# A change to a kernel

A Trainium2 kernel in raw Bass for eight cores. Each change is traced through the code before it is run; then its result is given, and at the end why.

## The inputs

From the reference program:

~~~python
kernel_name = 'mk_adaln_d1_jaxref_1024_f83685'
def setup_inputs(seed: int = 0):
    np.random.seed(seed)
    _w = jnp.asarray
    def _L0_attn_setup():
        import jax, jax.numpy as jnp
        import numpy as np
        B, S, D_IN = (4, 2048, 1024)
        D_Q = D_K = D_V = 1024
        key = jax.random.key(seed)
        ks = jax.random.split(key, 6)
        s = lambda d: 1.0 / np.sqrt(d)
        return {'x': jax.random.normal(ks[0], (B, S, D_IN), dtype=jnp.float32), 'Wk': jax.random.normal(ks[1], (D_K, D_IN), dtype=jnp.float32) * s(D_IN), 'Wq': jax.random.normal(ks[2], (D_Q, D_IN), dtype=jnp.float32) * s(D_IN), 'Wv': jax.random.normal(ks[3], (D_V, D_IN), dtype=jnp.float32) * s(D_IN), 'Wa': jax.random.normal(ks[4], (D_Q, D_K), dtype=jnp.float32) * s(D_K), 'Wb': jax.random.normal(ks[5], (D_V, D_V), dtype=jnp.float32) * s(D_V)}
    _L0_attn_in = _L0_attn_setup()
    def _L0_ffn_setup():
        import jax, jax.numpy as jnp
        import numpy as np
        BITS = 8
        LORA_RANK = 16
        LORA_ALPHA = 32
        SCALING = LORA_ALPHA / LORA_RANK
        def fake_quant_weight(w, bits=BITS):
            qmax = 2.0 ** (bits - 1) - 1
            scale = jnp.max(jnp.abs(w)) / qmax
            wq = jnp.clip(jnp.round(w / scale), -qmax - 1, qmax) * scale
            return w + jax.lax.stop_gradient(wq - w)
        def qat_lora_linear(x, W, b, A, B):
            Wq = fake_quant_weight(W)
            base = jnp.einsum('bsi,oi->bso', x, Wq) + b
            lora = jnp.einsum('bsr,or->bso', jnp.einsum('bsi,ri->bsr', x, A), B)
            return base + SCALING * lora
        key = jax.random.key(seed)
        ks = jax.random.split(key, 9)
        d, f = (1024, 4096)
        s_in = 1.0 / np.sqrt(d)
        s_ff = 1.0 / np.sqrt(f)
        return {'hidden_states': jax.random.normal(ks[0], (4, 2048, d), jnp.float32), 'W_fc': jax.random.normal(ks[1], (f, d), jnp.float32) * s_in, 'b_fc': jnp.zeros((f,), jnp.float32), 'A_fc': jax.random.normal(ks[2], (LORA_RANK, d), jnp.float32) * s_in, 'B_fc': jnp.zeros((f, LORA_RANK), jnp.float32), 'W_proj': jax.random.normal(ks[3], (d, f), jnp.float32) * s_ff, 'b_proj': jnp.zeros((d,), jnp.float32), 'A_proj': jax.random.normal(ks[4], (LORA_RANK, f), jnp.float32) * s_ff, 'B_proj': jnp.zeros((d, LORA_RANK), jnp.float32)}
    _L0_ffn_in = _L0_ffn_setup()
    _L0_c = _w((lambda *s: np.random.randn(*s).astype(np.float32) * 0.05)(4, 1024))
    _L0_wmod = _w((lambda *s: np.random.randn(*s).astype(np.float32) * 0.05)(1024, 6 * 1024) * (1024 ** -0.5))
    _d = {
        "L0_attn_x": _L0_attn_in["x"],
        "L0_attn_Wk": _L0_attn_in["Wk"],
        "L0_attn_Wq": _L0_attn_in["Wq"],
        "L0_attn_Wv": _L0_attn_in["Wv"],
        "L0_attn_Wa": _L0_attn_in["Wa"],
        "L0_attn_Wb": _L0_attn_in["Wb"],
        "L0_ffn_W_fc": _L0_ffn_in["W_fc"],
        "L0_ffn_b_fc": _L0_ffn_in["b_fc"],
        "L0_ffn_A_fc": _L0_ffn_in["A_fc"],
        "L0_ffn_B_fc": _L0_ffn_in["B_fc"],
        "L0_ffn_W_proj": _L0_ffn_in["W_proj"],
        "L0_ffn_b_proj": _L0_ffn_in["b_proj"],
        "L0_ffn_A_proj": _L0_ffn_in["A_proj"],
        "L0_ffn_B_proj": _L0_ffn_in["B_proj"],
        "L0_c": _L0_c,
        "L0_wmod": _L0_wmod,
    }
    _x0 = _d["L0_attn_x"]
    _d["L0_attn_x"] = jax.random.normal(jax.random.fold_in(jax.random.key(seed), 1), (4, 4096, 1024), dtype=_x0.dtype)
    del _x0
    return _d
~~~

## The kernel

This version passes the check below. Parts that the changes do not touch are left out, as marked.

~~~python
import numpy as np
import ml_dtypes
import concourse.bass as bass
import concourse.mybir as mybir
from concourse.bass_utils import run_bass_kernel_spmd
from concourse.alu_op_type import AluOpType as OP
from contextlib import ExitStack
F32 = mybir.dt.float32
BF16 = mybir.dt.bfloat16
I8 = mybir.dt.int8
AF = mybir.ActivationFunctionType
AX = mybir.AxisListType
S, OWN, D, FF, R = 4096, 2048, 1024, 4096, 16
NCH = 8
NQT = 16
NKT = 32
MAGIC = 12582912.0
SEG = ("sa", "ca", "ga", "sb", "cb", "gb")
SEG_COL = {"sa": 0, "ca": 1, "ga": 2, "sb": 3, "cb": 4, "gb": 5}
MACS = [4, 4, 4, 4, 4, 4, 4, 4] + [0] * 8
AMAX_A = [0, 0, 4, 4, 4, 4, 4, 4, 4] + [0] * 7
AMAX_B = [0, 0, 3, 3, 3, 3, 3, 3, 4] + [0] * 7
AMAX_C = [0, 0, 2, 2, 2, 2, 2, 2, 2] + [0] * 7
QUANT_A = [0] * 10 + [5, 5, 5, 5, 5, 5]
QUANT_B = [0] * 9 + [7, 5, 5, 5, 5, 5, 2]
I_FIN = 9
N_EARLY = 6
NQO = 8
LOADS = []
FREED = []
SLOT = []
RING0 = (0, 1, 2, 3, 10, 11, 12, 13, 4, 5, 6, 7)
RING1 = (4, 5, 6, 7, 0, 1, 2, 3)
def _stage(kind, k, sem, count, slot):
    LOADS.append((kind, k))
    FREED.append((sem, count))
    SLOT.append(slot)
def _wm(k, slot):
    _stage("wm", k, "mac", k + 1, slot)
def _x(k, slot):
    _stage("x", k, "xnp" if k % 2 else "xn", k // 2 + 1, slot)
# ... lines 42 to 54 left out
N_X = len(LOADS)
# ... lines 56 to 61 left out
N_START = len(LOADS)
RING = (0, 1, 2, 3, 8, 9)
_n = {"wm": 24, "am": 0, "qz": 0}
def _fill(kind, count):
    for _ in range(count):
        k = _n[kind]
        sem = {"wm": "mac", "am": "amx", "qz": "qz2"}[kind]
        _stage(kind, k, sem, k + 1, RING[(len(LOADS) - N_START) % 6])
        _n[kind] = k + 1
N_IT, N_FRONT = [], []
# ... lines 72 to 81 left out
PLACE = {what: n for n, what in enumerate(LOADS)}
BEFORE, USES = [], []
# ... lines 84 to 87 left out
SEMS = (
# ... lines 89 to 94 left out
    "trA", "trB", "tAe", "tBe", "pv", "ahv", "aht", "ahe", "op", "x1v", "ln2",
    "xr", "xr15", "x1t", "x1s0", "x1s1", "x1s2", "x1s3",
    "gmx", "gcp", "amx", "amr", "amst", "amg", "fin", "lora", "qz1", "qz2",
    "qf0", "qf1", "qf2", "qf3", "qf4", "qf5", "qf6", "qf7", "qp0", "qp1", "qp2", "qp3", "qp4", "qp5", "qp6", "qp7",
    "std2", "rs2", "wf0", "wf1", "wf2", "wf3", "wf4", "wf5", "wf6", "wf7",
    "wp0", "wp1", "wp2", "wp3", "gbl", "gbs", "fx0", "fx1", "fx2", "fx3", "fxn", "ftr", "fh2",
    "l1mm", "l1e", "fc", "gelu", "l2mm", "l2e", "pj", "pjm", "rl0", "rl1", "radd",
    "outv", "outd0", "outd1",
)
def build():
    nc = bass.Bass("TRN2", target_bir_lowering=False, dynamic_dma_scratch_size=4096)
    def dram(name, shape, dt, kind):
        return nc.dram_tensor(name, shape, dt, kind=kind).ap()
    def din(name, shape, dt=F32):
        return dram(name, shape, dt, "ExternalInput")
    x_in = din("x_in", [S, D])
    ccol_in = din("ccol_in", [128, 8])
    wmod_in = din("wmod_in", [D, 6 * D])
    wk_in = din("wk_in", [D, D])
    wq_in = din("wq_in", [D, D])
    wv_in = din("wv_in", [8, 128, 1024])
    wa_in = din("wa_in", [D, D])
    wbT_in = din("wbT_in", [D, D])
    wfcT_in = din("wfcT_in", [D, FF])
    wpjT_in = din("wpjT_in", [FF, D])
    bfc_in = din("bfc_in", [128, 32])
    bpj_in = din("bpj_in", [1, D])
    lora_in = din("lora_in", [4, 128, 1024])
    idb_in = din("idb_in", [128, 128], BF16)
    out_hbm = dram("out", [OWN, D], F32, "ExternalOutput")
    x1_hbm = dram("x1_sc", [OWN, D], F32, "Internal")
    q_hbm = dram("q_sc", [NQT, 128, D], BF16, "Internal")
    wfq_hbm = dram("wfq_sc", [D, FF], I8, "Internal")
    wpq_hbm = dram("wpq_sc", [FF, D], I8, "Internal")
    gb_hbm = dram("gb_sc", [1, D], F32, "Internal")
    am_hbm = dram("am_sc", [128, 2], F32, "Internal")
    es = ExitStack()
    def sb(name, cols, dt=F32):
        return es.enter_context(nc.sbuf_tensor(name, [128, cols], dt))
    KF = sb("KF", 32768, BF16)
    VT = sb("VT", 32768, BF16)
    R2 = sb("R2", 8192, BF16)
    R1 = sb("R1", 8192, BF16)
    R3 = sb("R3", 8192, BF16)
    ST = sb("ST", 4096)
    XR = sb("XR", 1024)
    MA = sb("MA", 2048)
    BC = sb("BC", 2304)
    QS = sb("QS", 2048, BF16)
    idb = sb("idb", 128, BF16)
    ones = sb("ones", 128)
    epsc = sb("epsc", 1)
    ccol = sb("ccol", 8)
    scol = sb("scol", 8)
    sab = sb("sab", 8, BF16)
    qadd = sb("qadd", 8)
    bfc = sb("bfc", 32)
    cols = {n: sb(n + "_col", 8) for n in ("sa", "ca", "sb", "cb")}
    bst = sb("bst", 24)
    mv = sb("mv", 64)
    std1 = sb("std1", 32)
    rstd1 = sb("rstd1", 32)
    nmr1 = sb("nmr1", 32)
    mv2 = sb("mv2", 32)
    std2 = sb("std2", 16)
    rstd2 = sb("rstd2", 16)
    mcol = sb("mcol", 16)
    lcol = sb("lcol", 16)
    amt = sb("amt", 64)
    amr = sb("amr", 2)
    amg = sb("amg", 2)
    inv = sb("inv", 2)
    inv2 = sb("inv2", 2)
    qsc = sb("qsc", 2)
    def stg(n):
        t = SLOT[n]
        if t < 4:
            return ST[:, t * 1024:(t + 1) * 1024]
        if t < 8:
            return R2[:, (t - 4) * 2048:(t - 3) * 2048].bitcast(F32)
        if t < 10:
            return R3[:, (t - 8) * 2048:(t - 7) * 2048].bitcast(F32)
        return VT[:, 8192 + (t - 10) * 2048:8192 + (t - 9) * 2048].bitcast(F32)
# ... lines 178 to 180 left out
    m_sb, wvb = R1[:], R1[:]
    alphaA, alphaB, alphaT = R2[:, 0:2048], R2[:, 2048:4096], R2[:, 4096:8192]
    acc = [MA[:, 0:1024], MA[:, 1024:2048]]
    ga_bc = BC[:, 0:1024]
    amb = MA[:, 1536:1792]
    ah = BC[:, 1024:1536].bitcast(BF16)
    ahT = BC[:, 1536:2048].bitcast(BF16)
    qout = [MA[:, j * 256:(j + 1) * 256].bitcast(I8) for j in range(4)] + [
        R3[:, 4096 + j * 512:4096 + (j + 1) * 512].bitcast(I8) for j in range(4)]
    afc = BC[:, 0:512].bitcast(BF16)
    bfcB = BC[:, 512:1024].bitcast(BF16)
    apj = BC[:, 2048:2304].bitcast(BF16)
    bpjB = MA[:, 1024:1536].bitcast(BF16)
    l1 = MA[:, 1536:1792].bitcast(BF16)
    l2 = MA[:, 1792:2048].bitcast(BF16)
    hid_tiles = [R2, R1]
    gbs_bc, gbb_bc = ST[:, 2048:3072], ST[:, 3072:4096]
    res = [MA[:, 0:1024], XR[:]]
    tmp = BC[:, 1024:1536]
    def hid(oc):
        return hid_tiles[oc // 16][:, (oc % 16) * 512:(oc % 16 + 1) * 512]
    def q_bank(n):
        return n % 4 if n < 24 else 4 + n % 2
    def res_rows(t):
        return MA[:, 0:1024] if t == 15 else XR[:]
    def head_bank(t):
        return BTA if t == 14 else BTB
    def proj_bank(t):
        return 0 if t == 14 else BO
    def fx_tile(kt):
        if kt in (2, 3):
            return R3[:, kt * 2048:(kt + 1) * 2048].bitcast(F32)
        return ST[:, (kt % 2) * 1024:(kt % 2 + 1) * 1024]
    def fx_sem(kt):
        return "fx%d" % (kt if kt < 4 else kt % 2)
    def ff_bank(kt):
        return 2 + kt % 2 if kt < 4 else BTA + kt % 2
    def tokens_after(n):
        if n < 8:
            return 8 + n // 2 if n % 2 == 1 else None
        return n + 4 if n < 24 else None
    def qblock(b):
        return R3[:, (b % 2) * 4096:(b % 2 + 1) * 4096]
    def h2(tb):
        return R3[:, (tb % 2) * 4096:(tb % 2 + 1) * 4096]
    def kf(half, ic, t0, n):
        o = half * 16384 + ic * 2048 + t0
        return KF[:, o:o + n]
    def kf_tile(kt):
        half, t0 = kt // 16, (kt % 16) * 128
        return KF[:, half * 16384:(half + 1) * 16384].rearrange(
            "p (i t) -> p i t", i=8)[:, :, t0:t0 + 128]
    PS = es.enter_context(nc.psum_tensor("PS", [128, 4096], F32))
    def bank(b):
        return PS[:, b * 512:(b + 1) * 512]
    def bankT(b):
        return PS[:, b * 512:(b + 1) * 512].bitcast(BF16)
    pE = PS[:, 0:2048]
    pO = PS[:, 2048:3072]
    BO, BTA, BTB = 4, 6, 7
    COL_BANK = {0: 4, 1: 5, 3: 7, 4: 7}
    sm = {n: es.enter_context(nc.semaphore("s_" + n)) for n in SEMS}
    def st_wait(e, n):
        e.wait_ge(sm["st%d" % SLOT[n]], 16 * USES[n])
    def seg_src(k):
        seg, kc = SEG[k // 8], k % 8
        c0 = SEG_COL[seg] * 1024
        return wmod_in[kc * 128:(kc + 1) * 128, c0:c0 + 1024]
    def w_src(k):
        if k < 32:
            ic, fq = k // 4, k % 4
            return wfcT_in[ic * 128:(ic + 1) * 128, fq * 1024:(fq + 1) * 1024]
        return wpjT_in[(k - 32) * 128:(k - 31) * 128, :]
    def w_dst(k):
        if k < 32:
            ic, fq = k // 4, k % 4
            return wfq_hbm[ic * 128:(ic + 1) * 128, fq * 1024:(fq + 1) * 1024]
        return wpq_hbm[(k - 32) * 128:(k - 31) * 128, :]
    def src_of(kind, k):
        if kind == "wm":
            return seg_src(k)
        if kind == "x":
            return x_in[k * 128:(k + 1) * 128, :]
        if kind in ("am", "qz"):
            return w_src(k)
        if kind == "wv":
            return wv_in[k]
        w = {"wa": wa_in, "wq": wq_in, "wk": wk_in, "wb": wbT_in}[kind]
        return w[k * 128:(k + 1) * 128, :]
    def qstore_sem(k):
        return "q%s%d" % ("f" if k < 32 else "p", k % NQO)
    def qstore_count(k):
        return sum(1 for j in range(0 if k < 32 else 32, k + 1) if j % NQO == k % NQO)
    def all_stored(e, ks):
        for j in range(NQO):
            e.wait_ge(sm[qstore_sem(max(k for k in ks if k % NQO == j))],
                      16 * qstore_count(max(k for k in ks if k % NQO == j)))
    with nc.Block() as blk:
        @blk.sync
        def _(e):
            e.dma_start(out=ccol[:], in_=ccol_in).then_inc(sm["ld0"], 16)
            e.dma_start(out=idb[:], in_=idb_in).then_inc(sm["ld0"], 16)
            e.dma_start(out=bfc[:], in_=bfc_in).then_inc(sm["ld0"], 16)
            def load(n):
                if BEFORE[n] is not None:
                    e.wait_ge(sm[FREED[BEFORE[n]][0]], FREED[BEFORE[n]][1])
                if SLOT[n] in (8, 9) and BEFORE[n] is None:
                    e.wait_ge(sm["vmm"], 16)
                e.dma_start(out=stg(n), in_=src_of(*LOADS[n])
                            ).then_inc(sm["st%d" % SLOT[n]], 16)
# ... lines 291 to 311 left out
            def fx_load(kt):
                if kt >= 4:
                    e.wait_ge(sm["fxn"], kt - 3 if kt < 6 else kt - 1)
                e.dma_start(out=fx_tile(kt), in_=x1_hbm[kt * 128:(kt + 1) * 128, :]
                            ).then_inc(sm[fx_sem(kt)], 16)
# ... lines 317 to 348 left out
        def _(e):
            e.memset(ones[:], 1.0)
            e.memset(epsc[:], 1e-5).then_inc(sm["kset"], 1)
            def cast(kind, c, dst):
                n = PLACE[(kind, c)]
                st_wait(e, n)
                e.tensor_copy(out=dst[:, c * 1024:(c + 1) * 1024], in_=stg(n)
                              ).then_inc(sm[kind], 1)
# ... lines 357 to 367 left out
            def quant_store(k):
                e.wait_ge(sm["qz2"], k + 1)
                e.dma_start(out=w_dst(k), in_=qout[k % NQO]).then_inc(sm[qstore_sem(k)], 16)
            qk = 0
            for i in range(NQT + 1):
# ... lines 373 to 376 left out
                if i == 10:
                    e.wait_ge(sm["gbst"], 16)
                    e.dma_start(out=afc, in_=lora_in[0]).then_inc(sm["lora"], 16)
                if i == 11:
                    e.dma_start(out=bfcB, in_=lora_in[1]).then_inc(sm["lora"], 16)
# ... lines 382 to 391 left out
                if i == I_FIN:
# ... lines 393 to 395 left out
                    e.dma_start(out=amb, in_=am_hbm.rearrange("p m -> (p m)")[None, :]
                                .to_broadcast([128, 256])).then_inc(sm["amg"], 16)
                if i == NQT:
                    all_stored(e, range(64))
# ... lines 400 to 423 left out
            for kt in range(16):
                s = kt % 2
                e.wait_ge(sm["rl%d" % s], 16 * (kt // 2 + 1))
                e.tensor_tensor(out=res[s], in0=res[s], in1=gbb_bc, op=OP.add
                                ).then_inc(sm["radd"], 1)
                if kt >= 1:
                    e.wait_ge(sm["outv"], 2 * kt)
# ... lines 431 to 439 left out
        def _(e):
            def mac(k):
# ... lines 442 to 444 left out
                if kc == 0:
# ... lines 446 to 449 left out
                    e.tensor_scalar(out=acc[seg % 2], in0=stg(n), scalar1=scol[:, 0:1],
                                    scalar2=None, op0=OP.mult).then_inc(sm["mac"], 1)
                else:
                    e.wait_ge(sm["mac"], k)
# ... lines 454 to 456 left out
            def col_evict(seg):
                e.wait_ge(sm["mpe"], seg + 1)
                e.tensor_scalar(out=cols[SEG[seg]][:], in0=bank(COL_BANK[seg])[:, 0:8],
                                scalar1=1.0 if SEG[seg] in ("ca", "cb") else 0.0,
                                scalar2=None, op0=OP.add).then_inc(sm["mev"], 1)
            def gate_evict(seg, nself):
                e.wait_ge(sm["gcp"], nself)
                e.scalar_tensor_tensor(out=acc[seg % 2], in0=ga_bc, scalar=-1.0, in1=ga_bc,
                                       op0=OP.mult, op1=OP.max).then_inc(sm["gmx"], 1)
                e.tensor_scalar(out=ga_bc, in0=ga_bc, scalar1=0.0, scalar2=2.0, op0=OP.is_ge,
                                op1=OP.mult)
                e.wait_ge(sm["gmx"], 2 * nself - 1)
                e.tensor_scalar(out=acc[seg % 2], in0=acc[seg % 2], scalar1=0.25, scalar2=None, op0=OP.max
                                ).then_inc(sm["gmx"], 1)
                e.wait_ge(sm["gmx"], 2 * nself)
                e.scalar_tensor_tensor(out=ga_bc, in0=ga_bc, scalar=-1.0, in1=acc[seg % 2],
                                       op0=OP.add, op1=OP.mult).then_inc(sm["mev"], 1)
            def ln_stats(k):
                n = PLACE[("x", k)]
                st_wait(e, n)
                o = (k % 2) * 12
                e.bn_stats(out=bst[:, o:o + 6], in_=stg(n)[:, 0:512])
                e.bn_stats(out=bst[:, o + 6:o + 12], in_=stg(n)[:, 512:1024]
                           ).then_inc(sm["bns"], 1)
                e.wait_ge(sm["bns"], k + 1)
                e.bn_aggr(out=mv[:, 2 * k:2 * k + 2], in_=bst[:, o:o + 12]).then_inc(sm["lnv"], 1)
            def ln_apply(k):
                n = PLACE[("x", k)]
                e.wait_ge(sm["lstd"], k + 1)
                e.reciprocal(out=rstd1[:, k:k + 1], in_=std1[:, k:k + 1]).then_inc(sm["rstd"], 1)
                e.wait_ge(sm["rstd"], k + 1)
                if k % 2 == 1:
# ... lines 489 to 499 left out
            def query_weight():
                e.wait_ge(sm["cmm"], 1)
                e.wait_ge(sm["mev"], 2)
                for ic in range(8):
                    e.tensor_scalar(out=m_sb[:, ic * 1024:(ic + 1) * 1024],
                                    in0=m_sb[:, ic * 1024:(ic + 1) * 1024],
                                    scalar1=cols["ca"][:, ic:ic + 1], scalar2=None, op0=OP.mult
                                    ).then_inc(sm["msc"], 1)
                e.tensor_tensor(out=qadd[:], in0=bank(4)[:, 0:8], in1=cols["ca"][:], op=OP.mult
                                ).then_inc(sm["qad"], 1)
# ... lines 510 to 531 left out
            def amax(k):
                n = PLACE[("am", k)]
                st_wait(e, n)
                e.tensor_reduce(out=amt[:, k:k + 1], in_=stg(n), axis=AX.X, op=OP.max,
                                apply_absolute_value=True).then_inc(sm["amx"], 1)
            def quant1(k):
                n = PLACE[("qz", k)]
                st_wait(e, n)
                e.tensor_scalar(out=stg(n), in0=stg(n), scalar1=inv[:, k // 32:k // 32 + 1],
                                scalar2=MAGIC, op0=OP.mult, op1=OP.add).then_inc(sm["qz1"], 1)
            def scales():
                e.wait_ge(sm["amx"], 64)
                for m in range(2):
                    e.tensor_reduce(out=amr[:, m:m + 1], in_=amt[:, m * 32:(m + 1) * 32],
                                    axis=AX.X, op=OP.max).then_inc(sm["amr"], 1)
            def scales2():
                e.wait_ge(sm["amg"], 16)
                e.tensor_reduce(out=amg[:], in_=amb.rearrange("p (q m) -> p m q", m=2),
                                axis=AX.X, op=OP.max).then_inc(sm["fin"], 1)
                e.wait_ge(sm["fin"], 1)
                e.reciprocal(out=inv2[:], in_=amg[:]).then_inc(sm["fin"], 1)
                e.tensor_scalar(out=qsc[:], in0=amg[:], scalar1=1.0 / 127.0, scalar2=None,
                                op0=OP.mult).then_inc(sm["fin"], 1)
# ... lines 555 to 560 left out
            def head_scale(t):
                e.wait_ge(sm["aht"], t + 1)
                for ic in range(8):
                    i_ = e.tensor_scalar(out=ahT[:, ic * 128:(ic + 1) * 128],
                                         in0=bankT(head_bank(t))[:, ic * 128:(ic + 1) * 128],
                                         scalar1=cols["ca"][:, ic:ic + 1],
                                         scalar2=cols["sa"][:, ic:ic + 1],
                                         op0=OP.mult, op1=OP.add)
                i_.then_inc(sm["ahe"], 1)
            def residual(t):
                rows = res_rows(t)
                if t == 15:
                    e.wait_ge(sm["xr15"], 16)
                else:
                    e.wait_ge(sm["xr"], 16 * (t + 1))
                for vc in range(2):
                    e.wait_ge(sm["op"], 2 * t + vc + 1)
                    e.tensor_tensor(out=rows[:, vc * 512:(vc + 1) * 512],
                                    in0=bank(proj_bank(t) + vc),
                                    in1=rows[:, vc * 512:(vc + 1) * 512], op=OP.add
                                    ).then_inc(sm["x1v"], 1)
                e.wait_ge(sm["x1v"], 2 * t + 2)
                e.bn_stats(out=bst[:, 0:6], in_=rows[:, 0:512])
                e.bn_stats(out=bst[:, 6:12], in_=rows[:, 512:1024]).then_inc(sm["bns"], 1)
                e.wait_ge(sm["bns"], 33 + t)
                e.bn_aggr(out=mv2[:, 2 * t:2 * t + 2], in_=bst[:, 0:12]).then_inc(sm["ln2"], 1)
            def sums(t):
                c, m = (t % 2) * 8, (t % 2) * 8
                e.wait_ge(sm["expB"], t + 1)
                e.scalar_tensor_tensor(out=lcol[:, c + 2:c + 3], in0=lcol[:, c:c + 1],
                                       scalar=mcol[:, m + 4:m + 5], in1=lcol[:, c + 1:c + 2],
                                       op0=OP.mult, op1=OP.add).then_inc(sm["linv"], 1)
                e.wait_ge(sm["linv"], 2 * t + 1)
                e.reciprocal(out=lcol[:, c + 3:c + 4], in_=lcol[:, c + 2:c + 3]
                             ).then_inc(sm["linv"], 1)
            def evict_a(i, g):
                b_ = BTB if i == NQT - 1 and g == 1 else BTA
                e.wait_ge(sm["trA"], 2 * i + g + 1)
                e.tensor_copy(out=alphaT[:, g * 1024:(g + 1) * 1024], in_=bankT(b_)
                              ).then_inc(sm["tAe"], 1)
            def ff_norm(kt):
                e.wait_ge(sm[fx_sem(kt)], 16 if kt < 4 else 16 * (kt // 2))
                if kt >= 2:
                    e.wait_ge(sm["ftr"], kt - 1)
                e.tensor_scalar(out=QS[:, (kt % 2) * 1024:(kt % 2 + 1) * 1024],
                                in0=fx_tile(kt),
                                scalar1=mv2[:, 2 * kt:2 * kt + 1], scalar2=rstd2[:, kt:kt + 1],
                                op0=OP.subtract, op1=OP.mult).then_inc(sm["fxn"], 1)
            def ff_evict(kt):
                tb, tt = kt // 4, kt % 4
                e.wait_ge(sm["ftr"], kt + 1)
                if tb == 0 and tt == 0:
                    e.wait_ge(sm["qz2"], 64)
                if tb >= 2 and tt == 0:
                    e.wait_ge(sm["fc"], 32 * (tb - 1))
                for ic in range(8):
                    o = ic * 512 + tt * 128
                    i_ = e.tensor_scalar(out=h2(tb)[:, o:o + 128],
                                         in0=bankT(ff_bank(kt))[:, ic * 128:(ic + 1) * 128],
                                         scalar1=cols["cb"][:, ic:ic + 1],
                                         scalar2=cols["sb"][:, ic:ic + 1],
                                         op0=OP.mult, op1=OP.add)
                i_.then_inc(sm["fh2"], 1)
            def ff_l1(tb):
                e.wait_ge(sm["l1mm"], tb + 1)
                e.tensor_scalar(out=l1, in0=bank(BTA), scalar1=inv2[:, 0:1], scalar2=None,
                                op0=OP.mult).then_inc(sm["l1e"], 1)
            mk, ak, qk = 16, 0, 0
            for i in range(NQT):
                m = (i % 2) * 8
                if i >= 1:
                    sums(i - 1)
# ... lines 633 to 668 left out
                e.tensor_reduce(out=mcol[:, m + 2:m + 3], in_=pE, axis=AX.X, op=OP.max,
                                negate=True).then_inc(sm["nm"], 1)
                e.wait_ge(sm["nm"], 3 * i + 1)
                e.tensor_tensor(out=mcol[:, m + 1:m + 2], in0=mcol[:, m:m + 1],
# ... lines 673 to 677 left out
                e.tensor_scalar(out=alphaA, in0=alphaA, scalar1=mcol[:, m + 4:m + 5],
                                scalar2=None, op0=OP.mult).then_inc(sm["resc"], 1)
                if i == 1:
                    for g in range(16):
# ... lines 682 to 707 left out
            ff_norm(2)
            ff_evict(1)
            ff_norm(3)
            residual(14)
            ff_evict(2)
            ff_evict(3)
            ff_l1(0)
            head_scale(15)
            residual(15)
            e.wait_ge(sm["gbl"], 32)
            e.tensor_tensor(out=gbb_bc, in0=gbs_bc, in1=gbb_bc, op=OP.mult).then_inc(sm["gbs"], 1)
            e.wait_ge(sm["gbs"], 1)
            e.tensor_scalar(out=gbs_bc, in0=gbs_bc, scalar1=qsc[:, 1:2], scalar2=None,
                            op0=OP.mult).then_inc(sm["gbs"], 1)
            e.wait_ge(sm["std2"], 2)
# ... lines 723 to 726 left out
            for tb in range(4):
                e.wait_ge(sm["l2mm"], 4 * (tb + 1))
                if tb > 0:
                    e.wait_ge(sm["pj"], 8 * tb)
                for j in range(4):
                    e.tensor_scalar(out=l2[32 * j:32 * j + 16, :],
                                    in0=bank(0)[32 * j:32 * j + 16, :],
                                    scalar1=inv2[32 * j:32 * j + 16, 1:2], scalar2=None,
                                    op0=OP.mult).then_inc(sm["l2e"], 1)
                if tb < 3:
                    ff_norm(4 * tb + 4)
                for tt in range(4):
                    kt = tb * 4 + tt
                    for vc in range(2):
                        e.wait_ge(sm["pj"], 2 * kt + vc + 1)
                        if kt * 2 + vc > 0:
                            e.wait_ge(sm["outv"], 2 * kt + vc)
                        e.tensor_tensor(out=tmp, in0=bank(BO + vc),
                                        in1=gbs_bc[:, vc * 512:(vc + 1) * 512], op=OP.mult
                                        ).then_inc(sm["pjm"], 1)
                        e.wait_ge(sm["pjm"], 2 * kt + vc + 1)
                        e.wait_ge(sm["radd"], kt + 1)
                        e.tensor_tensor(out=res[kt % 2][:, vc * 512:(vc + 1) * 512], in0=tmp,
                                        in1=res[kt % 2][:, vc * 512:(vc + 1) * 512], op=OP.add
                                        ).then_inc(sm["outv"], 1)
                        if tb < 3 and vc == 0 and tt < 3:
                            ff_evict(kt + 4)
                            ff_norm(kt + 5)
                        if tb < 3 and vc == 1 and tt == 2:
                            ff_evict(kt + 5)
                        if tb < 3 and vc == 0 and tt == 3:
                            ff_l1(tb + 1)
        @blk.scalar
        def _(e):
            e.wait_ge(sm["ld0"], 48)
            e.activation(out=scol[:], in_=ccol[:], func=AF.Silu).then_inc(sm["silu"], 1)
            def cast(kind, c, dst):
                n = PLACE[(kind, c)]
                st_wait(e, n)
                e.activation(out=dst[:, c * 1024:(c + 1) * 1024], in_=stg(n), func=AF.Copy
                             ).then_inc(sm[kind], 1)
            def std_dev(k):
                e.wait_ge(sm["lnv"], k + 1)
                e.activation(out=std1[:, k:k + 1], in_=mv[:, 2 * k + 1:2 * k + 2], func=AF.Sqrt,
                             bias=epsc[:, 0:1]).then_inc(sm["lstd"], 1)
            def keys(k):
                e.wait_ge(sm["xtr"], k + 1)
                if k == 16:
                    e.wait_ge(sm["mmm"], 16)
                e.activation(out=kf_tile(k),
                             in_=bankT(BTA + k % 2).rearrange("p (i t) -> p i t", i=8),
                             func=AF.Copy).then_inc(sm["kfe"], 1)
            def ln_apply(k):
                n = PLACE[("x", k)]
                st_wait(e, n)
                e.wait_ge(sm["nmean"], k // 2 + 1)
                if k == 17:
                    e.wait_ge(sm["t2mm"], 16)
                e.activation(out=VT[:, k * 1024:(k + 1) * 1024], in_=stg(n), func=AF.Identity,
                             scale=rstd1[:, k:k + 1], bias=nmr1[:, k:k + 1]
                             ).then_inc(sm["xnp"], 1)
            def queries(n):
                b, oc = n // 8, n % 8
                e.wait_ge(sm["qmm"], n + 1)
                if b >= 2 and oc == 0:
                    e.wait_ge(sm["qb%d" % (b - 2)], 16 * 4)
                if n == 0:
                    e.wait_ge(sm["qad"], 1)
                e.activation(out=qblock(b).rearrange("p (a o q) -> p a o q", a=4, o=8)[:, :, oc, :],
                             in_=bank(q_bank(n)).rearrange("p (a q) -> p a q", a=4),
                             func=AF.Identity, scale=cols["ca"][:, oc:oc + 1],
                             bias=qadd[:, oc:oc + 1]).then_inc(sm["qev"], 1)
            def query_store(b):
                e.wait_ge(sm["qev"], 8 * (b + 1))
                for a in range(4):
                    e.dma_start(out=q_hbm[4 * b + a], in_=qblock(b)[:, a * 1024:(a + 1) * 1024]
                                ).then_inc(sm["qb%d" % b], 16)
            def fold1(g):
                e.wait_ge(sm["t2mm"], g + 1)
                e.activation(out=t2_sb[:, g * 512:(g + 1) * 512], in_=bank(g % 8), func=AF.Copy
                             ).then_inc(sm["t2a"], 1)
            def fold2(g):
                e.wait_ge(sm["mmm"], g + 1)
                e.activation(out=m_sb[:, g * 512:(g + 1) * 512], in_=bank(g % 6), func=AF.Copy
                             ).then_inc(sm["ma"], 1)
# ... lines 812 to 839 left out
            def next_tokens(k):
                if k + 3 < 32:
                    std_dev(k + 3)
                if k + 2 < 32 and k % 2 == 1:
                    ln_apply(k + 2)
                keys(k)
# ... lines 846 to 855 left out
            def evict_b(i, g):
                e.wait_ge(sm["trB"], 2 * i + g + 1)
                o = 2048 + g * 1024
                b_ = BTB if i == NQT - 1 and g == 1 else BTA
                e.activation(out=alphaT[:, o:o + 1024], in_=bankT(b_), func=AF.Copy
                             ).then_inc(sm["tBe"], 1)
            def gate_copy(k):
                if k == 6:
                    e.wait_ge(sm["vev"], 16)
                e.wait_ge(sm["mpe"], k)
                e.activation(out=ga_bc, in_=pO, func=AF.Copy).then_inc(sm["gcp"], 1)
            def quant2(k):
                e.wait_ge(sm["qz1"], k + 1)
                if k >= NQO:
                    e.wait_ge(sm[qstore_sem(k - NQO)], 16 * qstore_count(k - NQO))
                if k == 0:
                    e.wait_ge(sm["mev"], 6)
                e.activation(out=qout[k % NQO], in_=stg(PLACE[("qz", k)]), func=AF.Copy,
                             bias=-MAGIC).then_inc(sm["qz2"], 1)
            def heads(i):
                c = (i % 2) * 8
                e.wait_ge(sm["pv"], i + 1)
                e.wait_ge(sm["linv"], 2 * i + 2)
                if i >= 1:
                    e.wait_ge(sm["aht"], i)
                e.activation(out=ah, in_=pO, func=AF.Copy, scale=lcol[:, c + 3:c + 4]
                             ).then_inc(sm["ahv"], 1)
# ... lines 883 to 935 left out
            for tb in range(4):
                for oc in range(32):
                    e.wait_ge(sm["fc"], tb * 32 + oc + 1)
                    if tb == 0 and oc == 0:
                        e.wait_ge(sm["pv"], 16)
                    if tb == 0 and oc == 16:
                        e.wait_ge(sm["op"], 32)
                    if tb > 0 and oc == 0:
                        e.wait_ge(sm["pj"], 8 * tb)
                    e.activation(out=hid(oc), in_=bank(oc % 8), func=AF.Gelu,
                                 bias=bfc[:, oc:oc + 1], scale=qsc[:, 0:1]
                                 ).then_inc(sm["gelu"], 1)
                if tb == 0:
                    e.wait_ge(sm["ln2"], 16)
# ... lines 950 to 952 left out
        def _(e):
            def mm(out, lhsT, rhs, k, n):
                return e.matmul(out=out, lhsT=lhsT, rhs=rhs, start=(k == 0), stop=(k == n - 1))
            def t2(g, c):
                kc, h = g // 2, g % 2
                return mm(bank(g % 8), wa_sb[:, c * 1024 + kc * 128:c * 1024 + (kc + 1) * 128],
                          wq_sb[:, c * 1024 + h * 512:c * 1024 + (h + 1) * 512], c, 8)
# ... lines 960 to 971 left out
            def tokens(k):
                e.wait_ge(sm["xnp" if k % 2 else "xn"], k // 2 + 1)
                if k == 0:
                    e.wait_ge(sm["ld0"], 48)
                if k >= 2:
                    e.wait_ge(sm["kfe"], k - 1)
                for ic in range(8):
                    i_ = e.transpose(out=bankT(BTA + k % 2)[:, ic * 128:(ic + 1) * 128],
                                     in_=VT[:, k * 1024 + ic * 128:k * 1024 + (ic + 1) * 128],
                                     identity=idb[:])
                i_.then_inc(sm["xtr"], 1)
            e.wait_ge(sm["wk"], 8)
            e.wait_ge(sm["t2a"], 16)
            for g in range(16):
                ic, h = g // 2, g % 2
                if g >= 6:
                    e.wait_ge(sm["ma"], g - 5)
                for kc in range(8):
                    i_ = mm(bank(g % 6),
                            t2_sb[:, kc * 1024 + ic * 128:kc * 1024 + (ic + 1) * 128],
                            wk_sb[:, kc * 1024 + h * 512:kc * 1024 + (h + 1) * 512], kc, 8)
# ... lines 993 to 995 left out
            def mod_cols(seg):
                e.wait_ge(sm["mac"], 8 * (seg + 1))
                for ic in range(8):
                    i_ = e.matmul(out=bank(COL_BANK[seg])[:, ic:ic + 1],
                                  lhsT=acc[seg % 2][:, ic * 128:(ic + 1) * 128],
                                  rhs=ones[:, 0:1], start=True, stop=True)
                i_.then_inc(sm["mpe"], 1)
            def mod_gate(seg):
                e.wait_ge(sm["mac"], 8 * (seg + 1))
                for h in range(2):
                    i_ = e.matmul(out=bank(BO + h), lhsT=ones[:],
                                  rhs=acc[seg % 2][:, h * 512:(h + 1) * 512],
                                  start=True, stop=True)
                i_.then_inc(sm["mpe"], 1)
            def vfold(ic):
                for h in range(2):
                    b_ = (6, 7, 4, 5)[(2 * ic + h) % 4]
                    for c in range(8):
                        i_ = mm(bank(b_),
                                wv_sb[:, ic * 1024 + c * 128:ic * 1024 + (c + 1) * 128],
                                wb_sb[:, c * 1024 + h * 512:c * 1024 + (h + 1) * 512], c, 8)
                    i_.then_inc(sm["vmm"], 1)
# ... lines 1018 to 1031 left out
            def query_shift():
                e.wait_ge(sm["ma"], 16)
                e.wait_ge(sm["sab"], 1)
                for oc in range(8):
                    for ic in range(8):
                        i_ = mm(bank(4)[:, oc:oc + 1],
                                m_sb[:, ic * 1024 + oc * 128:ic * 1024 + (oc + 1) * 128],
                                sab[:, ic:ic + 1], ic, 8)
                i_.then_inc(sm["cmm"], 1)
# ... lines 1041 to 1054 left out
            def scores(i, half, part):
                p = i % 2
                for oc in (2 * part, 2 * part + 1):
                    for jb in range(4):
                        i_ = mm(bank(jb), QS[:, p * 1024 + oc * 128:p * 1024 + (oc + 1) * 128],
                                kf(half, oc, jb * 512, 512), oc, 8)
                if part == 3:
                    i_.then_inc(sm["sB" if half else "sA"], 1)
            def flip(alpha, g, sem, b_=BTA):
                for j in range(8):
                    jb = g * 8 + j
                    i_ = e.transpose(out=bankT(b_)[:, j * 128:(j + 1) * 128],
                                     in_=alpha[:, jb * 128:(jb + 1) * 128], identity=idb[:])
                i_.then_inc(sm[sem], 1)
            def values(i, j0, j1):
                for jc in range(j0, j1):
                    for vc in range(2):
                        i_ = mm(bank(BO + vc), alphaT[:, jc * 128:(jc + 1) * 128],
                                VT[:, jc * 1024 + vc * 512:jc * 1024 + (vc + 1) * 512], jc, 32)
                if j1 == 32:
                    i_.then_inc(sm["pv"], 1)
            def heads_t(t):
                e.wait_ge(sm["ahv"], t + 1)
                for ic in range(8):
                    i_ = e.transpose(out=bankT(head_bank(t))[:, ic * 128:(ic + 1) * 128],
                                     in_=ah[:, ic * 128:(ic + 1) * 128], identity=idb[:])
                i_.then_inc(sm["aht"], 1)
            def out_proj(t):
                e.wait_ge(sm["ahe"], t + 1)
                for vc in range(2):
                    for ic in range(8):
                        i_ = mm(bank(proj_bank(t) + vc), ahT[:, ic * 128:(ic + 1) * 128],
                                wvb[:, ic * 1024 + vc * 512:ic * 1024 + (vc + 1) * 512], ic, 8)
                    i_.then_inc(sm["op"], 1)
# ... lines 1089 to 1166 left out
            def ff_tokens(kt):
                e.wait_ge(sm["fxn"], kt + 1)
                if kt >= 2:
                    e.wait_ge(sm["fh2"], kt - 1)
                for ic in range(8):
                    i_ = e.transpose(out=bankT(ff_bank(kt))[:, ic * 128:(ic + 1) * 128],
                                     in_=QS[:, (kt % 2) * 1024 + ic * 128:
                                            (kt % 2) * 1024 + (ic + 1) * 128], identity=idb[:])
                i_.then_inc(sm["ftr"], 1)
            def ff_l1(tb):
                e.wait_ge(sm["fh2"], 4 * (tb + 1))
                if tb == 0:
                    e.wait_ge(sm["lora"], 64)
                for ic in range(8):
                    i_ = mm(bank(BTA), afc[:, ic * 128:(ic + 1) * 128],
                            h2(tb)[:, ic * 512:(ic + 1) * 512], ic, 8)
                i_.then_inc(sm["l1mm"], 1)
            def ff_group(tb, G):
                n0 = tb * 32 + G * 4
                e.wait_ge(sm["l1e"], tb + 1)
                if G >= 2:
                    e.wait_ge(sm["gelu"], n0 - 4)
                elif tb > 0 and G == 0:
                    e.wait_ge(sm["gelu"], n0)
                    e.wait_ge(sm["l2e"], 4 * tb)
                elif tb > 0:
                    e.wait_ge(sm["pjm"], 8 * tb)
                if tb == 0:
                    e.wait_ge(sm["wf%d" % G], 16)
                for j in range(4):
                    e.matmul(out=bank((G * 4 + j) % 8),
                             lhsT=bfcB[32 * j:32 * (j + 1), G * 128:(G + 1) * 128],
                             rhs=l1[32 * j:32 * (j + 1), :], start=True, stop=False)
                for j in range(4):
                    oc = G * 4 + j
                    if tb == 0 and G == 0 and j == 1:
                        heads_t(15)
                    if tb == 0 and G == 0 and j == 3:
                        out_proj(15)
                    for ic in range(8):
                        o = ic * 4096 + oc * 128
                        i_ = e.matmul(out=bank(oc % 8), lhsT=KF[:, o:o + 128],
                                      rhs=h2(tb)[:, ic * 512:(ic + 1) * 512],
                                      start=False, stop=(ic == 7))
                    i_.then_inc(sm["fc"], 1)
            e.wait_ge(sm["tAe"], 31)
            e.wait_ge(sm["expB"], 16)
# ... lines 1214 to 1221 left out
            heads_t(14)
            values(15, 4, 12)
            out_proj(14)
            ff_tokens(2)
            values(15, 12, 16)
            ff_tokens(3)
            e.wait_ge(sm["tBe"], 32)
            values(15, 16, 28)
            ff_l1(0)
            values(15, 28, 32)
            e.wait_ge(sm["x1v"], 30)
            ff_group(0, 0)
            e.wait_ge(sm["x1v"], 32)
            for G in range(1, 8):
                ff_group(0, G)
            for tb in range(4):
                for hc in range(32):
                    e.wait_ge(sm["gelu"], tb * 32 + max(hc + 1, 25))
                    j = hc % 4
                    i_ = e.matmul(out=bank(0)[32 * j:32 * j + 16, :],
                                  lhsT=apj[:, hc * 16:(hc + 1) * 16], rhs=hid(hc),
                                  start=(hc < 4), stop=(hc >= 28))
                    if hc >= 28:
                        i_.then_inc(sm["l2mm"], 1)
                for tt in range(4):
                    kt = tb * 4 + tt
                    for vc in range(2):
                        if kt > 0:
                            e.wait_ge(sm["pjm"], 2 * (kt - 1) + vc + 1)
                        for hc in range(32):
                            if tb == 0 and tt == 0 and vc == 0 and hc % 8 == 0:
                                e.wait_ge(sm["wp%d" % (hc // 8)], 16)
                            o = hc * 1024 + vc * 512
                            e.matmul(out=bank(BO + vc), lhsT=hid(hc)[:, tt * 128:(tt + 1) * 128],
                                     rhs=VT[:, o:o + 512], start=(hc == 0), stop=False)
                        if tt == 0 and vc == 0:
                            e.wait_ge(sm["l2e"], 4 * (tb + 1))
                        e.matmul(out=bank(BO + vc), lhsT=l2[:, tt * 128:(tt + 1) * 128],
                                 rhs=bpjB[:, vc * 512:(vc + 1) * 512],
                                 start=False, stop=True).then_inc(sm["pj"], 1)
                        if tb < 3 and vc == 0 and tt < 3:
                            ff_tokens(kt + 4)
                        if tb < 3 and vc == 1 and tt == 2:
                            ff_tokens(kt + 5)
                        if tb < 3 and vc == 0 and tt == 3:
                            ff_l1(tb + 1)
                if tb < 3:
# ... lines 1269 to 1271 left out
_NC_CACHE = {}
def _get_nc():
    if "nc" not in _NC_CACHE:
        _NC_CACHE["nc"] = build()
    return _NC_CACHE["nc"]
def kernel(L0_attn_x, L0_attn_Wk, L0_attn_Wq, L0_attn_Wv, L0_attn_Wa, L0_attn_Wb,
           L0_ffn_W_fc, L0_ffn_b_fc, L0_ffn_A_fc, L0_ffn_B_fc, L0_ffn_W_proj,
           L0_ffn_b_proj, L0_ffn_A_proj, L0_ffn_B_proj, L0_c, L0_wmod):
    def f32(a):
        return np.ascontiguousarray(np.asarray(a, dtype=np.float32))
# ... lines 1282 to 1287 left out
        for ic in range(8):
# ... lines 1289 to 1294 left out
    for hc in range(32):
# ... lines 1296 to 1298 left out
    common = {
        "wmod_in": f32(L0_wmod),
        "wk_in": f32(L0_attn_Wk),
        "wq_in": f32(L0_attn_Wq),
        "wv_in": f32(np.asarray(L0_attn_Wv).reshape(8, 128, 8, 128).transpose(2, 1, 0, 3)
                     .reshape(8, 128, 1024)),
        "wa_in": f32(L0_attn_Wa),
        "wbT_in": f32(np.asarray(L0_attn_Wb).T),
        "wfcT_in": f32(np.asarray(L0_ffn_W_fc).T),
        "wpjT_in": f32(np.asarray(L0_ffn_W_proj).T),
        "bfc_in": f32(np.asarray(L0_ffn_b_fc).reshape(32, 128).T),
        "bpj_in": f32(np.asarray(L0_ffn_b_proj).reshape(1, D)),
        "lora_in": lora,
        "idb_in": np.eye(128, dtype=ml_dtypes.bfloat16),
    }
    in_maps = []
    for c in range(8):
        b, hf = c // 2, c % 2
        xb = x[b]
        m = dict(common)
        m["x_in"] = np.ascontiguousarray(np.concatenate(
            [xb[hf * OWN:(hf + 1) * OWN], xb[(1 - hf) * OWN:(2 - hf) * OWN]], axis=0))
        m["ccol_in"] = np.ascontiguousarray(c_all[b].reshape(8, 128).T)
        in_maps.append(m)
    nc = _get_nc()
# ... lines 1324 to 1330 left out
~~~

## The check

Each version is built for the chip and then run in the instruction-level simulator with its race detector on. The run must end, and the outputs must be finite and agree with the reference within bounds. A version can fail by a data race, a semaphore race, a deadlock, NaN or inf, wrong values, a read of memory that it has not written, or a refusal by the build. The simulator fills memory that was never written with NaN and refuses most reads of bytes that still belong to an earlier tile.

## Change 1, to the kernel above

~~~diff
--- before.py
+++ after.py
@@ -98,7 +98,7 @@
     "qf0", "qf1", "qf2", "qf3", "qf4", "qf5", "qf6", "qf7", "qp0", "qp1", "qp2", "qp3", "qp4", "qp5", "qp6", "qp7",
     "std2", "rs2", "wf0", "wf1", "wf2", "wf3", "wf4", "wf5", "wf6", "wf7",
     "wp0", "wp1", "wp2", "wp3", "gbl", "gbs", "fx0", "fx1", "fx2", "fx3", "fxn", "ftr", "fh2",
-    "l1mm", "l1e", "fc", "gelu", "l2mm", "l2e", "pj", "pjm", "rl0", "rl1", "radd",
+    "l1mm", "l1p", "l1s", "l1e", "fc", "gelu", "l2mm", "l2e", "pj", "pjm", "rl0", "rl1", "radd",
     "outv", "outd0", "outd1",
 )
 def build():
@@ -120,7 +120,7 @@
     bfc_in = din("bfc_in", [128, 32])
     bpj_in = din("bpj_in", [1, D])
     lora_in = din("lora_in", [4, 128, 1024])
-    idb_in = din("idb_in", [128, 128], BF16)
+    idb_in = din("idb_in", [128, 256], BF16)
     out_hbm = dram("out", [OWN, D], F32, "ExternalOutput")
     x1_hbm = dram("x1_sc", [OWN, D], F32, "Internal")
     q_hbm = dram("q_sc", [NQT, 128, D], BF16, "Internal")
@@ -141,7 +141,8 @@
     MA = sb("MA", 2048)
     BC = sb("BC", 2304)
     QS = sb("QS", 2048, BF16)
-    idb = sb("idb", 128, BF16)
+    idbs = sb("idb", 256, BF16)
+    l1p = sb("l1p", 512, BF16)
     ones = sb("ones", 128)
     epsc = sb("epsc", 1)
     ccol = sb("ccol", 8)
@@ -187,6 +188,7 @@
     ahT = BC[:, 1536:2048].bitcast(BF16)
     qout = [MA[:, j * 256:(j + 1) * 256].bitcast(I8) for j in range(4)] + [
         R3[:, 4096 + j * 512:4096 + (j + 1) * 512].bitcast(I8) for j in range(4)]
+    idb, fold4 = idbs[:, 0:128], idbs[:, 128:256]
     afc = BC[:, 0:512].bitcast(BF16)
     bfcB = BC[:, 512:1024].bitcast(BF16)
     apj = BC[:, 2048:2304].bitcast(BF16)
@@ -279,7 +281,7 @@
         @blk.sync
         def _(e):
             e.dma_start(out=ccol[:], in_=ccol_in).then_inc(sm["ld0"], 16)
-            e.dma_start(out=idb[:], in_=idb_in).then_inc(sm["ld0"], 16)
+            e.dma_start(out=idbs[:], in_=idb_in).then_inc(sm["ld0"], 16)
             e.dma_start(out=bfc[:], in_=bfc_in).then_inc(sm["ld0"], 16)
             def load(n):
                 if BEFORE[n] is not None:
@@ -621,9 +623,14 @@
                                          scalar2=cols["sb"][:, ic:ic + 1],
                                          op0=OP.mult, op1=OP.add)
                 i_.then_inc(sm["fh2"], 1)
+            def ff_l1_parts(tb):
+                e.wait_ge(sm["l1mm"], 4 * (tb + 1))
+                if tb >= 1:
+                    e.wait_ge(sm["l1s"], tb)
+                e.tensor_copy(out=l1p[:], in_=bank(BTA)).then_inc(sm["l1p"], 1)
             def ff_l1(tb):
-                e.wait_ge(sm["l1mm"], tb + 1)
-                e.tensor_scalar(out=l1, in0=bank(BTA), scalar1=inv2[:, 0:1], scalar2=None,
+                e.wait_ge(sm["l1s"], tb + 1)
+                e.tensor_scalar(out=l1, in0=bank(BTB), scalar1=inv2[:, 0:1], scalar2=None,
                                 op0=OP.mult).then_inc(sm["l1e"], 1)
             mk, ak, qk = 16, 0, 0
             for i in range(NQT):
@@ -711,6 +718,7 @@
             residual(14)
             ff_evict(2)
             ff_evict(3)
+            ff_l1_parts(0)
             ff_l1(0)
             head_scale(15)
             residual(15)
@@ -755,6 +763,7 @@
                         if tb < 3 and vc == 1 and tt == 2:
                             ff_evict(kt + 5)
                         if tb < 3 and vc == 0 and tt == 3:
+                            ff_l1_parts(tb + 1)
                             ff_l1(tb + 1)
         @blk.scalar
         def _(e):
@@ -978,7 +987,7 @@
                 for ic in range(8):
                     i_ = e.transpose(out=bankT(BTA + k % 2)[:, ic * 128:(ic + 1) * 128],
                                      in_=VT[:, k * 1024 + ic * 128:k * 1024 + (ic + 1) * 128],
-                                     identity=idb[:])
+                                     identity=idb)
                 i_.then_inc(sm["xtr"], 1)
             e.wait_ge(sm["wk"], 8)
             e.wait_ge(sm["t2a"], 16)
@@ -1064,7 +1073,7 @@
                 for j in range(8):
                     jb = g * 8 + j
                     i_ = e.transpose(out=bankT(b_)[:, j * 128:(j + 1) * 128],
-                                     in_=alpha[:, jb * 128:(jb + 1) * 128], identity=idb[:])
+                                     in_=alpha[:, jb * 128:(jb + 1) * 128], identity=idb)
                 i_.then_inc(sm[sem], 1)
             def values(i, j0, j1):
                 for jc in range(j0, j1):
@@ -1077,7 +1086,7 @@
                 e.wait_ge(sm["ahv"], t + 1)
                 for ic in range(8):
                     i_ = e.transpose(out=bankT(head_bank(t))[:, ic * 128:(ic + 1) * 128],
-                                     in_=ah[:, ic * 128:(ic + 1) * 128], identity=idb[:])
+                                     in_=ah[:, ic * 128:(ic + 1) * 128], identity=idb)
                 i_.then_inc(sm["aht"], 1)
             def out_proj(t):
                 e.wait_ge(sm["ahe"], t + 1)
@@ -1171,16 +1180,25 @@
                 for ic in range(8):
                     i_ = e.transpose(out=bankT(ff_bank(kt))[:, ic * 128:(ic + 1) * 128],
                                      in_=QS[:, (kt % 2) * 1024 + ic * 128:
-                                            (kt % 2) * 1024 + (ic + 1) * 128], identity=idb[:])
+                                            (kt % 2) * 1024 + (ic + 1) * 128], identity=idb)
                 i_.then_inc(sm["ftr"], 1)
             def ff_l1(tb):
                 e.wait_ge(sm["fh2"], 4 * (tb + 1))
                 if tb == 0:
                     e.wait_ge(sm["lora"], 64)
-                for ic in range(8):
-                    i_ = mm(bank(BTA), afc[:, ic * 128:(ic + 1) * 128],
-                            h2(tb)[:, ic * 512:(ic + 1) * 512], ic, 8)
-                i_.then_inc(sm["l1mm"], 1)
+                for h in range(2):
+                    for j in range(4):
+                        ic = 2 * j + h
+                        i_ = e.matmul(out=bank(BTA)[32 * j:32 * (j + 1), :],
+                                      lhsT=afc[:, ic * 128 + 32 * j:ic * 128 + 32 * (j + 1)],
+                                      rhs=h2(tb)[:, ic * 512:(ic + 1) * 512],
+                                      start=(h == 0), stop=(h == 1))
+                        if h == 1:
+                            i_.then_inc(sm["l1mm"], 1)
+            def ff_l1_sum(tb):
+                e.wait_ge(sm["l1p"], tb + 1)
+                e.matmul(out=bank(BTB), lhsT=fold4, rhs=l1p[:], start=True, stop=True
+                         ).then_inc(sm["l1s"], 1)
             def ff_group(tb, G):
                 n0 = tb * 32 + G * 4
                 e.wait_ge(sm["l1e"], tb + 1)
@@ -1226,9 +1244,11 @@
             values(15, 12, 16)
             ff_tokens(3)
             e.wait_ge(sm["tBe"], 32)
-            values(15, 16, 28)
+            values(15, 16, 26)
             ff_l1(0)
-            values(15, 28, 32)
+            values(15, 26, 31)
+            ff_l1_sum(0)
+            values(15, 31, 32)
             e.wait_ge(sm["x1v"], 30)
             ff_group(0, 0)
             e.wait_ge(sm["x1v"], 32)
@@ -1254,6 +1274,8 @@
                             o = hc * 1024 + vc * 512
                             e.matmul(out=bank(BO + vc), lhsT=hid(hc)[:, tt * 128:(tt + 1) * 128],
                                      rhs=VT[:, o:o + 512], start=(hc == 0), stop=False)
+                            if tb < 3 and tt == 3 and vc == 1 and hc == 15:
+                                ff_l1_sum(tb + 1)
                         if tt == 0 and vc == 0:
                             e.wait_ge(sm["l2e"], 4 * (tb + 1))
                         e.matmul(out=bank(BO + vc), lhsT=l2[:, tt * 128:(tt + 1) * 128],
@@ -1309,7 +1331,8 @@
         "bfc_in": f32(np.asarray(L0_ffn_b_fc).reshape(32, 128).T),
         "bpj_in": f32(np.asarray(L0_ffn_b_proj).reshape(1, D)),
         "lora_in": lora,
-        "idb_in": np.eye(128, dtype=ml_dtypes.bfloat16),
+        "idb_in": np.concatenate([np.eye(128), np.kron(np.ones((4, 4)), np.eye(32))], axis=1
+                                 ).astype(ml_dtypes.bfloat16),
     }
     in_maps = []
     for c in range(8):
~~~

### Trace

1. The hunks in order:
 - `SEMS`: adds "l1p" and "l1s".
 - `idb_in`: widened to [128, 256] BF16.
 - SBUF: tensor "idb" goes from 128 to 256 BF16 columns (`idbs`), and `l1p` is a new tensor of 512 BF16 columns.
 - Views: `idb` and `fold4` are cut from `idbs`.
 - Sync: the load fills `idbs`, still on `ld0`.
 - Vector: new `ff_l1_parts` copies bank 6 to `l1p`. `ff_l1` now reads bank 7 after `l1s`. Two call sites gain the parts call.
 - Tensor: four transposes take `idb` instead of `idb[:]`.
 - Tensor: `ff_l1` becomes 8 matmuls of 32 columns in four partition groups of bank 6, with `l1mm` now +4 per block.
 - Tensor: new `ff_l1_sum` multiplies `fold4` by `l1p` into bank 7.
 - Tensor: `values(15, …)` is re-split at 26 and 31, with the sum before the last piece. A sum is also placed at tt 3, vc 1, hc 15.
 - Host: `idb_in` gets eye(128) beside kron(ones(4,4), eye(32)).

2. Semaphore count. The printed rows hold 81 names and six rows are hidden, so two more are unlikely to reach the limit. The name "l1p" serves a semaphore ("s_l1p") and a tensor ("l1p"), which are distinct strings.

3. Do the new SBUF bytes fit? Almost every large buffer is already allocated, so the total is formed per partition from the printed `sb(...)` lines, before the change.
 - KF 65536 + VT 65536 = 131072.
 - R2, R1, R3 at 16384 each and ST at 16384: 196608.
 - XR 4096: 200704. MA 8192: 208896. BC 9216: 218112. QS 4096: 222208.
 - idb 256: 222464. ones 512: 222976. epsc 4: 222980.
 - ccol 32, scol 32, sab 16, qadd 32: 223092.
 - bfc 128, four `cols` 128: 223348. bst 96: 223444. mv 256: 223700.
 - std1, rstd1, nmr1 384: 224084. mv2 128: 224212. std2 and rstd2 128: 224340. mcol and lcol 128: 224468.
 - amt 256: 224724. amr, amg, inv, inv2, qsc 40: 224764.

4. The limit. The Trainium skill's SBUF page gives 224 KiB active per partition, 229376 bytes, less the DMA-descriptor scratch, which it puts at 16 KiB by default. This kernel sets `dynamic_dma_scratch_size=4096`, so 229376 − 4096 = 225280 remain. The old total of 224764 fits with 516 bytes left. It would not fit under the default scratch (about 208 KiB), which supports reading the argument as the per-partition scratch size.

5. The growth is 256 bytes for the second half of "idb" and 512 × 2 = 1024 bytes for `l1p`, 1280 in all. The new total is 226044, which is 764 over 225280. Does the diff release anything? No `sb(...)` line is removed or narrowed. Could tensors share an address? Each is entered through `es.enter_context` and stays live until the build ends, so no context exits early. Lines 178 to 180 are left out. They stand after the `stg` helper, beside lines that make views, and a further allocation there could only raise the sum. Rounding tensors up also only raises it. The allocation therefore does not fit.

6. The remaining places. Operand rules: `out=bank(BTA)[32 * j:32 * (j + 1), :]` starts at partition 0, 32, 64 or 96, a legal column tile, with K = 128 and M = 32. The copy from PSUM fp32 to SBUF BF16 is legal on the vector engine. The output of `fold4` times `l1p` is [128, 512] fp32, one bank.

7. Accumulation. For h = 0, j = 0..3 each start a separate quadrant of bank 6. The PSUM page says `first_mm` clears only the quadrants written, so starting j = 1 does not disturb j = 0. For h = 1 each quadrant gets its second term: j = 0 sums ic 0 and 1, j = 3 sums ic 6 and 7. All eight blocks are covered. The fold matrix then adds rows equal modulo 32, so every group of 32 holds the full sum if the four column groups of `afc` are replicas. The host fill is left out. `B_fc` is zero, however, so values there hardly reach the output.

8. Bank 7 at block 0. Who read it last? `evict_b(15, 1)`, and the tensor queue has `e.wait_ge(sm["tBe"], 32)` earlier. `evict_a(15, 1)` also uses bank 7. That is `tAe` 32, and its wait is not among the printed lines ahead of the sum. The sum waits `l1p` ≥ 1, though, and the copy follows on the vector queue, where `evict_a` also runs. `heads_t(15)` rewrites bank 7 only after `ff_group(0, 0)` has waited `l1e` ≥ 1, by which time `ff_l1` has read it.

9. Later blocks, with tb = 0 giving sum 1. `ff_tokens(5)` and `ff_tokens(7)` use bank 7 and `ff_tokens(4)` and `ff_tokens(6)` bank 6. `ff_l1(1)` waits `fh2` ≥ 8, so all are evicted. The vector queue then waits `l1mm` ≥ 8, copies, and sets `l1p` = 2. The tensor queue at kt 3, vc 1 passes `pjm` ≥ 6, runs hc 0..15, meets `l1p` ≥ 2 and sets `l1s` = 2. The vector engine then writes `l1`, before it needs `pj` ≥ 8. No cycle arises, and tb = 2 (sum 3) runs alike with `l1mm` 16, `l1p` 4 and `l1s` 4.

10. Overwrites of `l1p`: `e.wait_ge(sm["l1s"], tb)` puts the prior sum's read ahead of the new copy. Interleaving the sum into `values` or the projection leaves banks 4 and 5 untouched, since its start flag clears bank 7 alone. `fold4` arrives with `ld0` ≥ 48, awaited in `tokens(0)`.

11. Weighing. The synchronisation and arithmetic of the rewrite hold on the printed lines. The space sum does not: 226044 bytes against 225280, independent of schedule and met during the build, before any simulation. The residual doubt is whether the scratch argument counts exactly as read here. The forecast is that the build refuses the kernel for lack of SBUF space.

Verdict before the run: the build refuses it (chance of passing: 17 in 100).

### Result

The version was refused by the build.

~~~text
AssertionError: ran out of SBUF while allocating tensor std1 (dt.float32[128, 32]); need 128B, have 96B (base=229248, top=229344)
  line 1346, in kernel: nc = _get_nc()
  line 1297, in _get_nc: _NC_CACHE["nc"] = build()
  line 156, in build: std1 = sb("std1", 32)
  line 133, in sb: return es.enter_context(nc.sbuf_tensor(name, [128, cols], dt))
~~~

## Trying a fix

Step 5 found the missing space. The message stops at `std1`, which needs 128B but has 96B between base 229248 and top 229344. A repair must shed nearly all 1280 added bytes: `l1` can hold the partials, and 32 columns carry the whole fold pattern.

~~~diff
--- before.py
+++ after.py
@@ -121,5 +121,5 @@
     bpj_in = din("bpj_in", [1, D])
     lora_in = din("lora_in", [4, 128, 1024])
-    idb_in = din("idb_in", [128, 256], BF16)
+    idb_in = din("idb_in", [128, 160], BF16)
     out_hbm = dram("out", [OWN, D], F32, "ExternalOutput")
     x1_hbm = dram("x1_sc", [OWN, D], F32, "Internal")
@@ -142,6 +142,5 @@
     BC = sb("BC", 2304)
     QS = sb("QS", 2048, BF16)
-    idbs = sb("idb", 256, BF16)
-    l1p = sb("l1p", 512, BF16)
+    idbs = sb("idb", 160, BF16)
     ones = sb("ones", 128)
     epsc = sb("epsc", 1)
@@ -189,5 +188,5 @@
     qout = [MA[:, j * 256:(j + 1) * 256].bitcast(I8) for j in range(4)] + [
         R3[:, 4096 + j * 512:4096 + (j + 1) * 512].bitcast(I8) for j in range(4)]
-    idb, fold4 = idbs[:, 0:128], idbs[:, 128:256]
+    idb, fold4 = idbs[:, 0:128], idbs[:, 128:160]
     afc = BC[:, 0:512].bitcast(BF16)
     bfcB = BC[:, 512:1024].bitcast(BF16)
@@ -627,8 +626,8 @@
                 e.wait_ge(sm["l1mm"], 4 * (tb + 1))
                 if tb >= 1:
-                    e.wait_ge(sm["l1s"], tb)
-                e.tensor_copy(out=l1p[:], in_=bank(BTA)).then_inc(sm["l1p"], 1)
+                    e.wait_ge(sm["l1s"], 4 * tb)
+                e.tensor_copy(out=l1, in_=bank(BTA)).then_inc(sm["l1p"], 1)
             def ff_l1(tb):
-                e.wait_ge(sm["l1s"], tb + 1)
+                e.wait_ge(sm["l1s"], 4 * (tb + 1))
                 e.tensor_scalar(out=l1, in0=bank(BTB), scalar1=inv2[:, 0:1], scalar2=None,
                                 op0=OP.mult).then_inc(sm["l1e"], 1)
@@ -1198,6 +1197,7 @@
             def ff_l1_sum(tb):
                 e.wait_ge(sm["l1p"], tb + 1)
-                e.matmul(out=bank(BTB), lhsT=fold4, rhs=l1p[:], start=True, stop=True
-                         ).then_inc(sm["l1s"], 1)
+                for j in range(4):
+                    e.matmul(out=bank(BTB)[32 * j:32 * (j + 1), :], lhsT=fold4, rhs=l1,
+                             start=True, stop=True).then_inc(sm["l1s"], 1)
             def ff_group(tb, G):
                 n0 = tb * 32 + G * 4
@@ -1332,5 +1332,5 @@
         "bpj_in": f32(np.asarray(L0_ffn_b_proj).reshape(1, D)),
         "lora_in": lora,
-        "idb_in": np.concatenate([np.eye(128), np.kron(np.ones((4, 4)), np.eye(32))], axis=1
+        "idb_in": np.concatenate([np.eye(128), np.kron(np.ones((4, 1)), np.eye(32))], axis=1
                                  ).astype(ml_dtypes.bfloat16),
     }
~~~

Growth falls from 1280 to 64 bytes. From the message's base, with small tensors padded to 32 bytes, the end is about 229216, below 229344. `l1` is free for partials: its previous readers precede the `l1mm` matmuls, and its final write waits for all four fold reads through `l1s`. Four quadrant matmuls reproduce the old fold. Hidden allocations or host fills, and the race detector's first view of the rewrite, are the remaining risks; passing is likely. Chance of passing: 88 in 100.

The patched version passed the check.

The pass confirms that the build places every tensor and that the reworked fold raises nothing in the simulator; the patched version was not run on a chip. The patch cures the shortage. It gives up the separate partials buffer and the single 128-column fold matmul, now four of 32 columns. "nearly all 1280": by padded sums 1088 had to go; the patch removes 1216. The end near 229216 was not printed by the run.

## Why change 1 failed

The deciding rule is that all live tensors must fit below the builder's top; it comes from the message. `std1` is only the first tensor that does not fit.

Before the change, slack protected these lines. The tensors printed ahead of `std1` sum to 224980 bytes in the changed version, 4268 below the reported base. `dynamic_dma_scratch_size=4096` likely accounts for 4096, and 32-byte padding of `epsc` and `sab` for 44; no printed line names the last 128. On that reading the original kernel ends 192 bytes below the top, and the changed one 1088 above it.

On a chip. The build refuses this version, so no program exists and nothing reaches a chip.

The trace in hindsight. The forecast was right, by the right cause: step 5 decided it, from the 1280 bytes that no line gives back.

Step 4, "225280 remain": the message's base and top leave about 225120 for these tensors (229376 less 32 at the top and 4224 at the base). "516 bytes left" is 192 once tensors are padded to 32 bytes.

Step 5, "764 over 225280": with padding the overrun is 1088. It noted that rounding "only raises" the sum but did not add it.

The raw sums of step 3 recount correctly. Step 4's reading of the scratch argument was a guess, which the base of 229248 fits. The refusal left steps 6 to 10 not run for this version. The patched version keeps the split sums and their places in the queues, and its pass agrees with those steps, though its fold and its partials buffer differ.

To carry over. When a change adds or widens an SBUF tensor in a kernel that nearly fills the memory, add up every live allocation per partition, with the scratch and a 32-byte padding of small tensors, before tracing any synchronisation.
